# A change to a kernel

A Trainium2 kernel in raw Bass. Each change is traced through the code before it is run; then its result is given, and at the end why.

## The inputs

From the reference program:

~~~python
kernel_name = 'mk_lm_tower_d1_tok_ids768_r4_43e9fb'
~~~

The reference program's inputs, by name, type and shape:

~~~text
x: int32 [64, 128]
L0_tok_weight: float32 [50257, 192]
L0_attn_gate1: float32 []
L0_attn_in_proj_w: float32 [1030, 192]
L0_attn_conv_w: float32 [640, 4]
L0_attn_conv_b: float32 [640]
L0_attn_dt_bias: float32 [6]
L0_attn_A_log: float32 [6]
L0_attn_D: float32 [6]
L0_attn_norm_w: float32 [384]
L0_attn_out_proj_w: float32 [192, 384]
L0_ffn_Wsc: float32 [192, 4]
L0_ffn_bsc: float32 [4]
L0_ffn_W1c: float32 [4, 192, 768]
L0_ffn_b1c: float32 [4, 768]
L0_ffn_W2c: float32 [4, 768, 192]
L0_ffn_b2c: float32 [4, 192]
L0_ffn_Wsu: float32 [192, 4]
L0_ffn_bsu: float32 [4]
L0_ffn_W1u: float32 [4, 192, 768]
L0_ffn_b1u: float32 [4, 768]
L0_ffn_W2u: float32 [4, 768, 192]
L0_ffn_b2u: float32 [4, 192]
~~~

## The kernel

This version passes the check below. Parts that the changes do not touch are left out, as marked.

~~~python
from contextlib import ExitStack
import concourse.bass as bass
from concourse import mybir
F32 = mybir.dt.float32
I32 = mybir.dt.int32
BF16 = mybir.dt.bfloat16
ALU = mybir.AluOpType
ACT = mybir.ActivationFunctionType
AX = mybir.AxisListType
ds = bass.ds
P = 128
SEQS, L = 64, 128
NT = SEQS * L
D = 192
DB = D - P
GS = 4
NG = SEQS // GS
GL = GS * L
INNER, STATE, TAPS, HD = 384, 128, 4, 64
HEADS = INNER // HD
XBC = INNER + 2 * STATE
XT, ZT = XBC // P, INNER // P
PROJ = 2 * INNER + 2 * STATE + HEADS
# ... lines 24 to 26 left out
NE = 4
CAP = NT // NE
LIST = NT
NLIST = NE * LIST + P
DUMMY = NT
UT = 4
TL = UT * P
# ... lines 34 to 47 stand in the diff
def wait_apart(eng, sem, value, marks):
    if not (isinstance(value, int) and value <= 0):
        eng.wait_ge(sem, value)
        if not isinstance(value, int):
            eng.sem_inc(marks, 1)
class Chain:
    def __init__(self, eng, sem, turn, steps):
        self.eng, self.sem, self.base, self.steps, self.n = eng, sem, turn * steps, steps, 0
    def __call__(self, ins, marks=None):
        self.n += 1
        ins.then_inc(self.sem, 1)
        if marks is None:
            self.eng.wait_ge(self.sem, self.base + self.n)
        else:
            wait_apart(self.eng, self.sem, self.base + self.n, marks)
    def end(self):
        assert self.n == self.steps, (self.n, self.steps)
def stages(i, u):
    it = 4 * i + u
# ... lines 67 to 72 stand in the diff
    with eng.Fori(1, NG // 4) as i:
        for u in range(4):
            body(i, u)
    for u in range(4):
        body(NG // 4, u)
def build(nc, A, out):
    with ExitStack() as ctx:
        def sb(name, shape, dt=F32, c=ctx):
            return c.enter_context(nc.sbuf_tensor(name, shape, dt))
        def sem(name):
            return ctx.enter_context(nc.semaphore(name))
# ... lines 84 to 86 left out
        list_c = nc.dram_tensor("list_c", [NLIST, 1], I32, kind="Internal").ap()
        list_u = nc.dram_tensor("list_u", [NLIST, 1], I32, kind="Internal").ap()
        out_rows = out.rearrange("b l c -> (b l) c")
        ident = sb("ident", [P, P])
        ones = sb("ones", [P, P])
# ... lines 92 to 95 left out
        fill = sb("fill", [P, NLIST // P], I32)
# ... lines 97 to 99 left out
        w4 = sb("w4", [P, NE])
# ... lines 101 to 113 left out
        iota = sb("iota", [1, TT[0] + 1])
        base_e = sb("base_e", [1, NE])
        a = ctx.enter_context(ExitStack())
        win_a, win_b = sb("win_a", [P, PROJ], c=a), sb("win_b", [DB, PROJ], c=a)
# ... lines 118 to 126 stand in the diff
        xn = sb("xn", [P, GS, D], c=a)
        hx = sb("hx", [P, 4, GS, D], c=a)
        q1 = sb("q1", [P, 3, GS], c=a)
        st1, mv1 = sb("st1", [P, GS, 6], c=a), sb("mv1", [P, GS, 2], c=a)
        ve1, rstd1 = sb("ve1", [P, 2, GS], c=a), sb("rstd1", [P, 2, GS], c=a)
        xt_a, xt_b = sb("xt_a", [P, 2, GL], c=a), sb("xt_b", [DB, 2, GL], c=a)
        xbc = sb("xbc", [P, 2, XT, GL], c=a)
        zs = sb("zs", [P, 2, ZT, GL], c=a)
        dtr, dab, dtu = (sb(n, [P, 2, GS, HEADS], c=a) for n in ("dtr", "dab", "dtu"))
# ... lines 136 to 138 left out
        dec = sb("dec", [P, 2, HEADS, P], c=a)
        mix = sb("mix", [P, 2, HEADS, P], c=a)
        cbm = sb("cbm", [P, P], c=a)
        xd = sb("xd", [P, 2, INNER], c=a)
        ybuf = sb("ybuf", [P, 2, ZT, GL], c=a)
        ysq = sb("ysq", [P, ZT, GL], c=a)
        ms, rs = sb("ms", [P, GS], c=a), sb("rs", [P, GS], c=a)
        hr = sb("hr", [P, 2, GS, 2 * D], c=a)
# ... lines 147 to 153 stand in the diff
        dest = sb("dest", [P, GS], c=a)
        desti, toki = sb("desti", [P, 2, GS], I32, c=a), sb("toki", [P, 2, GS], I32, c=a)
        a.close()
        w1a_u = sb("w1a_u", [P, NE * F])
        w1b_u = sb("w1b_u", [P, NE * FH])
        w2s_u = sb("w2s_u", [P, NE * FC * D])
        b1s_u, b2s_u = sb("b1s_u", [P, NE * FC]), sb("b2s_u", [P, NE * D])
# ... lines 161 to 169 left out
        og = sb("og", [P, UT, D])
# ... lines 171 to 173 left out
        NC = NE * SEQS + NE
        cnt_a, cnt_b, ones_b, lt_b = (sb(n, [P, w], BF16) for n, w in (("cnt_a", NC), ("cnt_b", NC), ("ones_b", P), ("lt_b", P)))
        ht = sb("ht", [P, 2, F])
        osb = sb("osb", [P, UT, D])
# ... lines 178 to 184 stand in the diff
        s_gath = [sem(f"gathered{p}") for p in range(2)]
        s_ve, s_rstd, s_xn, s_hx = sem("var1"), sem("rstd1_s"), sem("xn_s"), sem("hx_s")
        s_tr1, s_xt = sem("transposed1"), sem("xt_s")
# ... lines 188 to 203 stand in the diff
        s_su = [sem(f"listed_u{p}") for p in range(2)]
        s_dts, s_free = sem("dt_values"), sem("stage_a_done")
        marks_dve, marks_pe, marks_pool, marks_act, marks_sp = (
            sem(f"marks_{n}") for n in ("dve", "pe", "pool", "act", "sp"))
# ... lines 208 to 214 stand in the diff
        f_w, f_c, f_t, f_x, f_m1, f_ge, f_m2, f_r, f_o = (of_both(n) for n in (
            "turn_weights", "tile_ids_copied",
            "tile_transposed", "tile_x", "tile_hidden_product", "tile_gelu", "tile_out_product", "tile_rest", "tile_out"))
        f_id, f_g, f_s = ([[sem(f"{n}{m}_{u}") for u in range(UT)] for m in range(2)]
                          for n in ("tile_ids", "tile_gathered", "tile_scattered"))
        s_first = sem("first_mixture_done")
# ... lines 221 to 229 left out
        def load_biases(eng, to, names, done):
            for dst_, name in zip(to, names):
                eng.dma_start(dst_[:, :], A[name]).then_inc(done, 16)
        def load_expert(eng, e, to, names, done):
# ... lines 234 to 236 left out
            for n in range(2):
                eng.dma_start(w1b_[n * DB:(n + 1) * DB, ds(e * FH, FH)],
                              w1[ds(e, 1), P:D, n * FH:(n + 1) * FH].rearrange("e p f -> p (e f)")).then_inc(done, 16)
            eng.dma_start(w2_[:, ds(e * FC * D, FC * D)].rearrange("p (c n) -> p c n", c=FC),
                          w2[ds(e, 1), :, :].rearrange("e (c p) n -> p (e c) n", p=P)).then_inc(done, 16)
        def experts_sp(sp, m):
            sp.wait_ge(s_tab, m + 1)
            if m == 0:
                sp.wait_ge(s_fill, 32)
                for p in range(2):
                    sp.wait_ge(s_sc[p], FILLED + 64 * (NG // 2))
# ... lines 248 to 252 left out
            def body(i, u, t):
                row = sp.value_load(turn_of[m][0:1, 0, ds(i, 1)], min_val=0, max_val=NLIST - TL)
                wait_apart(sp, f_c[m], UT * (i - 1) + u + 1, marks_sp)
                wait_apart(sp, f_g[m][u], 16 * (m + 1) * i, marks_sp)
                sp.dma_start(ids[:, u, :], lists[ds(row + u * P, P), :]).then_inc(f_id[m][u], 16)
            turn(0, body)
            turns(sp, m, body)
        @block.sync
        def _(sp):
            sp.dma_start(xids[:, 0:SEQS], A["x_t"]).then_inc(s_ids, 16)
            for dst_, src in (
# ... lines 264 to 273 stand in the diff
            sp.wait_ge(s_const, 1)
            sp.dma_start(list_u.rearrange("(p n) o -> p (n o)", p=P), fill[:, :]).then_inc(s_fill, 16)
            sp.dma_start(hr_dram[NT:NT + P, :], zrow[:, :]).then_inc(s_fill, 16)
            sp.wait_ge(s_xn, 1)
            load_biases(sp, (b1s, b2s), ("b1c", "b2c"), s_wc)
            for e in range(NE):
                load_expert(sp, e, (w1a, w1b, w2s), ("w1c", "w2c"), s_wc)
            def body(i, u):
                g = stages(i, u)[3]
                if g is not None:
                    sp.wait_ge(s_xn2, g + 1)
                    sp.dma_start(hr_by_seq[:, ds(GS * g, GS), :], hr[:, (u + 1) % 2, :, :]).then_inc(s_st[(u + 1) % 2], 16)
# ... lines 286 to 289 left out
        def _(pool):
            chain = [0]
            def link(ins):
                chain[0] += 1
                ins.then_inc(c_pool, 1)
                pool.wait_ge(c_pool, chain[0])
# ... lines 296 to 299 left out
            nc.gpsimd.iota(tok[:, :], pattern=[[L, SEQS]], base=0, channel_multiplier=1)
            link(nc.gpsimd.memset(ones[:, :], 1.0))
            for t_, off, mul, pat in ((le, 0, -1, 1), (lt, -1, -1, 1), (gt, -1, 1, -1)):
                nc.gpsimd.affine_select(out=t_[:, :], in_=ones[:, :], compare_op=ALU.is_ge, fill=0.0, base=off,
                                        pattern=[[pat, P]], channel_multiplier=mul)
            link(nc.gpsimd.affine_select(out=ident[:, :], in_=ones[:, :], compare_op=ALU.is_equal, fill=0.0, base=0,
# ... lines 306 to 318 stand in the diff
                wait_apart(pool, s_ve, g - 1, marks_pool)
                nc.gpsimd.tensor_copy(gidx[:, p, :], xids[:, ds(GS * g, GS)]).then_inc(s_idx, 1)
                wait_apart(pool, s_idx, g + 1, marks_pool)
                for j in range(GS):
                    nc.gpsimd.indirect_dma_start(
                        out=gath[:, p, j, :], out_offset=None, in_=A["table"][:, :],
                        in_offset=bass.IndirectOffsetOnAxis(ap=gidx[:, p, j:j + 1], axis=0)).then_inc(s_gath[p], 16)
            def body(i, u):
                g1, g2, g3, g4, g5 = stages(i, u)
                def seg_left(g, p, j):
                    wait_apart(pool, s_dt, g + 1, marks_pool)
                    wait_apart(pool, s_sg, GS * g + j - 1, marks_pool)
                    nc.gpsimd.tensor_tensor(seg_l[:, j % 2, :, :], le[:, :].unsqueeze(1).broadcast_to([P, HEADS, P]),
                                            dta[:, p, j, :].unsqueeze(2).broadcast_to([P, HEADS, P]),
                                            ALU.mult).then_inc(s_sl, 1)
                def gate_y(j):
                    if g3 is None:
                        return
                    p, js = u % 2, slice(j * L, (j + 1) * L)
                    if j == 0:
                        wait_apart(pool, s_z, g3 + 1, marks_pool)
# ... lines 340 to 350 stand in the diff
                if g4 is not None:
                    wait_apart(pool, s_ms, g4 + 1, marks_pool)
                    nc.gpsimd.tensor_tensor(rs[:, :], ms[:, :], neghalf[:, :], ALU.pow).then_inc(s_rs, 1)
                if g3 is not None:
                    seg_left(g3, u % 2, 3)
                if g1 is not None:
                    wait_apart(pool, s_ve, g1 + 1, marks_pool)
                    nc.gpsimd.tensor_tensor(rstd1[:, u % 2, :], ve1[:, u % 2, :], neghalf[:, :], ALU.pow).then_inc(s_rstd, 1)
                    first = isinstance(g1, int) and g1 == 0
                    wait_apart(pool, s_rstd, g1 + 1, marks_pool)
                    wait_apart(pool, s_tr1, 2 * g1, marks_pool)
# ... lines 362 to 369 left out
                if g1 is not None:
                    wait_apart(pool, s_xn, g1 + 1, marks_pool)
                    wait_apart(pool, s_h1, 2 * (g1 - 3), marks_pool)
# ... lines 373 to 376 left out
                if g4 is not None:
                    wait_apart(pool, s_ve2, g4 + 1, marks_pool)
                    nc.gpsimd.tensor_tensor(rstd2[:, :], ve2[:, :], neghalf[:, :], ALU.pow).then_inc(s_rstd2, 1)
                    wait_apart(pool, s_rstd2, g4 + 1, marks_pool)
                    nc.gpsimd.tensor_tensor(nm2[:, :], mv2[:, :, 0], rstd2[:, :], ALU.mult).then_inc(s_nm2, 1)
                    wait_apart(pool, s_nm2, g4 + 1, marks_pool)
                    nc.gpsimd.tensor_scalar(nm2[:, :], nm2[:, :], -1.0, 1.0, ALU.mult, ALU.mult).then_inc(s_nr2, 1)
                gate_y(3)
                if g2 is not None:
                    seg_left(g2, (u + 1) % 2, 1)
                if g5 is not None:
                    p = u % 2
                    wait_apart(pool, s_dest, CREDIT + g5 + 1, marks_pool)
                    for j in range(GS):
                        nc.gpsimd.indirect_dma_start(
# ... lines 392 to 397 stand in the diff
            pipeline(pool, body)
            def list_dropped(i, p, half):
                g = 2 * i + p
                if half == 0:
                    wait_apart(pool, s_su[p], 64 * i, marks_pool)
                    nc.gpsimd.tensor_copy(slot4[:, p, :], slot_u[:, ds(GS * g, GS)])
                    nc.gpsimd.tensor_copy(tok4[:, p, :], tok[:, ds(GS * g, GS)]).then_inc(s_s4, 1)
                    wait_apart(pool, s_s4, g + 1, marks_pool)
# ... lines 406 to 410 left out
            def experts(m):
                def gather_tile(i, u, t):
                    wait_apart(pool, f_id[m][u], 16 * (i + 1), marks_pool)
                    wait_apart(pool, f_r[m], t - UT + 1, marks_pool)
                    wait_apart(pool, f_t[m], t - UT + 1, marks_pool)
                    nc.gpsimd.indirect_dma_start(
                        out=xg[:, u, :], out_offset=None, in_=hr_dram[:, :],
                        in_offset=bass.IndirectOffsetOnAxis(ap=ids[:, u, :], axis=0)).then_inc(f_g[m][u], 16)
# ... lines 419 to 423 left out
                def scatter_tile(u, t):
                    wait_apart(pool, f_o[m], t + 1, marks_pool)
                    wait_apart(pool, f_c[m], t + 1, marks_pool)
# ... lines 427 to 470 left out
        def _(act):
# ... lines 472 to 474 left out
            def body(i, u):
                g1, g2, g3, g4, g5 = stages(i, u)
                def decays(j):
# ... lines 478 to 482 left out
                    nc.scalar.activation(dec[:, j % 2, 3:6, :], sg1[:, 0:3 * P].rearrange("p (h s) -> p h s", h=3),
                                         ACT.Exp).then_inc(s_e, 1)
                def start(m):
# ... lines 486 to 488 left out
                    if m == 0:
                        wait(act, s_y2, GS * (g2 - 1))
                    act.wait_ge(s_mm, (XT + ZT) * g2 + m + 1)
                    if m < XT:
                        nc.scalar.activation(xbc[:, p, m, :], mm[m % 2][:, :], ACT.Identity, bias=cb[:, m:m + 1],
                                             scale=cw[:, m, TAPS - 1:TAPS]).then_inc(s_ci, 1)
                    elif m == XT:
                        nc.scalar.copy(zs[:, p, m - XT, :], mm[m % 2][:, :]).then_inc(s_zc, 1)
                    else:
                        nc.scalar.activation(zs[:, p, m - XT, :], mm[m % 2][:, :], ACT.Silu).then_inc(s_zc, 1)
                def silus():
# ... lines 500 to 502 left out
                    act.wait_ge(s_cv, XT * (g2 + 1))
                    nc.scalar.activation(xbc[:, p, :, :], xbc[:, p, :, :], ACT.Silu).then_inc(s_xbc, 1)
                    act.wait_ge(s_zc, ZT * g2 + 1)
                    nc.scalar.activation(zs[:, p, 0, :], zs[:, p, 0, :], ACT.Silu).then_inc(s_z, 1)
                def from_tp(g, k, half):
                    rows = (P, DB)[half]
                    if g is None:
# ... lines 510 to 537 stand in the diff
                    act.wait_ge(s_d, CREDIT + g5 + 1)
                    wait(act, s_oh, CREDIT + g5)
                    nc.scalar.activation(el[:, :, :, :], dl[:, :, :, :], ACT.Exp).then_inc(s_el, 1)
# ... lines 541 to 547 left out
                if g4 is not None:
                    p = (u + 1) % 2
                    act.wait_ge(s_nr2, g4 + 1)
                    for j in range(GS):
                        last = nc.scalar.activation(hr[:, p, j, D:2 * D], hr[:, p, j, 0:D], ACT.Identity,
                                                    bias=nm2[:, j:j + 1], scale=rstd2[:, j:j + 1])
                    last.then_inc(s_xn2, 1)
            pipeline(act, body)
            def experts(m):
                b1_ = (b1s, b1s_u)[m]
                def copy_x(T, u):
                    act.wait_ge(f_t[m], T + 1)
                    wait(act, f_m1[m], T - 1)
# ... lines 561 to 564 left out
                def gelus(T, u, e):
                    wait(act, f_m2[m], T - 1)
                    wait_apart(act, f_m1[m], T + 1, marks_act)
# ... lines 568 to 596 left out
        def _(pe):
            mmul = nc.tensor.matmul
            pe.wait_ge(s_const, 1)
            pe.wait_ge(s_wa, n_wa)
            pe.wait_ge(s_prep, 1)
            def body(i, u):
                g1, g2, g3, g4, g5 = stages(i, u)
                def cap(v):
                    return min(v, NG) if isinstance(v, int) else v
# ... lines 606 to 613 left out
                def cbx(j):
                    if g3 is None:
                        return
                    p, js = u % 2, slice(j * L, (j + 1) * L)
# ... lines 618 to 623 left out
                def y(j):
                    if g3 is None:
                        return
                    pe.wait_ge(s_m, GS * g3 + j + 1)
                    wait(pe, s_yd, GS * g3 + j)
                    for h in range(HEADS):
                        r = (h % 2) * HD
# ... lines 631 to 651 stand in the diff
                    p = (u + 1) % 2
                    if m < 2:
                        wait(pe, s_zc, ZT * (g2 - 1) + m + 2)
                    elif m - 2 < XT:
                        pe.wait_ge(s_cv, XT * g2 + m - 1)
                    else:
                        pe.wait_ge(s_zc, ZT * g2 + m - 1 - XT)
# ... lines 659 to 684 stand in the diff
                                        ybuf[:, (u + 1) % 2, c, (2 * q + j) * L:(2 * q + j + 1) * L],
                                        wo[:, c, :], start=(c == 0), stop=(c == ZT - 1))
                    last.then_inc(s_o, 1)
                def to_tp(g, k, half):
                    if g is None:
                        return
                    rows, c0 = (P, DB)[half], half * P
                    if half == 0:
                        pe.wait_ge((s_xn, s_xn2)[k - 1], g + 1)
# ... lines 694 to 732 stand in the diff
                to_tp(g5, 2, 1)
# ... lines 734 to 743 stand in the diff
                project(4)
                cbx(2)
                out_product(0)
# ... lines 747 to 750 left out
                out_product(1)
# ... lines 752 to 759 left out
            mmul(yb[:, 0:NE], ones[:, :], acc[:, 0, :], start=True, stop=True).then_inc(s_cnt, 1)
            def experts(m):
                w2_ = (w2s, w2s_u)[m]
                def transpose_x(i, u, T):
                    pe.wait_ge(f_g[m][u], 16 * (m + 1) * (i + 1))
                    wait(pe, f_x[m], T)
                    nc.tensor.transpose(tp[:, 0:P], xg[:, u, D:D + P], ident[:, :])
                    nc.tensor.transpose(tp[0:DB, P:2 * P], xg[:, u, D + P:2 * D], ident[:, :]).then_inc(f_t[m], 1)
                def hidden_product(i, u, T):
                    if u == 0:
                        pe.wait_ge(f_w[m], i + 1)
                    pe.wait_ge(f_x[m], T + 1)
                    wait(pe, f_ge[m], T - 1)
# ... lines 773 to 781 left out
                def out_product(i, u, T):
# ... lines 783 to 814 left out
        def _(dve):
            v = nc.vector
            ts, tt, stt = v.tensor_scalar, v.tensor_tensor, v.scalar_tensor_tensor
            n_setup = [0]
            def link(ins):
                n_setup[0] += 1
                ins.then_inc(c_setup, 1)
                dve.wait_ge(c_setup, n_setup[0])
# ... lines 823 to 850 left out
            def body(i, u):
                g1, g2, g3, g4, g5 = stages(i, u)
# ... lines 853 to 855 left out
                r8 = lambda t_: t_[:, :, :, :].rearrange("p j r e -> p (j r) e")
                b8 = lambda t_: t_[:, :, :].rearrange("p j r -> p (j r)").unsqueeze(2).broadcast_to([P, GS * 2, NE])
                def clip():
# ... lines 859 to 862 left out
                    for j in range(GS):
                        last = ts(h0[:, j, :], h0[:, j, :], -QMAX, q1[:, 1, j:j + 1], ALU.max, ALU.mult)
# ... lines 865 to 867 left out
                    if isinstance(g1, int) and g1 == 0:
                        dve.wait_ge(s_rstd, 1)
                        for j in range(GS):
# ... lines 871 to 883 stand in the diff
                        op0=ALU.mult, op1=ALU.max).then_inc(s_dab, 1)
                def steps_softplus():
                    if g2 is None:
                        return
                    p, link = (u + 1) % 2, chains["soft"]
                    flat = lambda t_: t_.rearrange("p j h -> p (j h)")
                    U, DTR, DTS = flat(dtu[:, p, :, :]), flat(dtr[:, p, :, :]), flat(dts[:, p, :, :])
                    S1, S2, S3 = flat(sp1[:, :, :]), flat(sp2[:, :, :]), flat(sp3[:, :, :])
                    dve.wait_ge(s_u, g2 + 1)
# ... lines 893 to 903 left out
                    tt(DTS, S3, S2, ALU.add).then_inc(s_dts, 1)
                    dve.wait_ge(s_dts, g2 + 1)
                    tt(dta[:, p, :, :], dts[:, p, :, :], nega[:, :].unsqueeze(1).broadcast_to([P, GS, HEADS]),
                       ALU.mult).then_inc(s_dt, 1)
                def conv(m):
                    if g2 is None:
                        return
                    p, link = (u + 1) % 2, chains["tap"]
                    dve.wait_ge(s_ci, XT * g2 + m + 1)
                    src = mm[m % 2][:, :].rearrange("p (j t) -> p j t", j=GS)
                    dst_ = xbc[:, p, m, :].rearrange("p (j t) -> p j t", j=GS)
                    for back in range(1, TAPS):
                        ins = stt(out=dst_[:, :, back:L], in0=src[:, :, 0:L - back],
                                  scalar=cw[:, m, TAPS - 1 - back:TAPS - back], in1=dst_[:, :, back:L],
                                  op0=ALU.mult, op1=ALU.add)
                        if back < TAPS - 1:
                            link(ins)
                    ins.then_inc(s_cv, 1)
                def weights(j):
# ... lines 923 to 929 left out
                    tt(xd[:, j % 2, :].rearrange("p (h n) -> p h n", h=HEADS),
                       cx[:, P:4 * P].rearrange("p (h n) -> p h n", h=HEADS),
                       dts[:, p, j, :].unsqueeze(2).broadcast_to([P, HEADS, HD]), ALU.mult).then_inc(s_xd, 1)
# ... lines 933 to 935 left out
                def y(j):
                    if g3 is None:
                        return
                    p, js = u % 2, slice(j * L, (j + 1) * L)
                    if j == 0:
                        wait(dve, s_o, 2 * (g3 - 1))
                    dve.wait_ge(s_yp, GS * g3 + j + 1)
                    for c in range(ZT):
                        last = stt(out=ybuf[:, p, c, js], in0=xbc[:, p, c, js], scalar=dskip[:, c:c + 1],
                                   in1=yb[:, c * P:(c + 1) * P], op0=ALU.mult, op1=ALU.add)
                    last.then_inc(s_yd, 1)
# ... lines 947 to 954 stand in the diff
                    p = (u + 1) % 2
                    if q == 0:
                        dve.wait_ge(s_rs, g4 + 1)
                        dve.wait_ge(s_hx, g4 + 1)
                        wait(dve, s_st[p], CREDIT + 16 * earlier(i, u, 3))
                    dve.wait_ge(s_o, 2 * g4 + q + 1)
# ... lines 961 to 964 left out
                    last.then_inc(s_h1, 1)
                def stats2():
                    if g4 is None:
                        return
                    dve.wait_ge(s_h1, 2 * g4 + 2)
                    norm_stats(lambda j: hr[:, (u + 1) % 2, j, 0:D], st2, mv2, ve2[:, :], chains["h1"]).then_inc(s_ve2, 1)
                    chains["h1"].end()
                def logits():
# ... lines 973 to 985 stand in the diff
                        return
                    link = chains["pick2"]
                    dve.wait_ge(s_el, CREDIT + g5 + 1)
                    wait(dve, s_dest, CREDIT + g5)
                    link(v.tensor_reduce(e8[:, :, :], el[:, :, :, :], AX.X, ALU.max))
                    v.tensor_reduce(s8[:, :, :], el[:, :, :, :], AX.X, ALU.add)
                    link(tt(r8(pk), r8(el), b8(e8), ALU.is_equal))
# ... lines 993 to 1003 left out
                    ins.then_inc(s_oh, 1)
                def places():
                    if g5 is None:
                        return
                    p, link = u % 2, chains["pick2"]
                    dve.wait_ge(s_pf, g5 + 1)
                    link(tt(dst[:, :, :], misc[:, PFC:PFC + GS * NE].rearrange("p (j e) -> p j e", j=GS), oh[:, :, 0, :],
                            ALU.mult))
                    link(v.tensor_reduce(dest[:, :], dst[:, :, :], AX.X, ALU.add))
                    link.end()
                    wait(dve, s_sc[p], FILLED + 64 * earlier(i, u, 4))
# ... lines 1015 to 1033 stand in the diff
                pick()
                y(2)
                residual(1)
                weights(3)
# ... lines 1038 to 1047 left out
            def link(ins):
                nf[0] += 1
                ins.then_inc(c_find, 1)
                dve.wait_ge(c_find, nf[0])
            dve.wait_ge(s_dest, CREDIT + NG)
# ... lines 1053 to 1159 left out
            def experts(m):
                b2_ = (b2s, b2s_u)[m]
                def body(i, u, t):
# ... lines 1163 to 1166 left out
                    tt(osb[:, u, :], rest, b2_[:, ds(e * D, D)], ALU.add).then_inc(f_r[m], 1)
# ... lines 1168 to 1171 left out
                    tt(osb[:, u, :], outp[u % 2][:, 0:D], osb[:, u, :], ALU.add).then_inc(f_o[m], 1)
# ... lines 1173 to 1190 left out
                    turn(0, body)
                    turns(dve, m, body)
            experts(0)
            dve.wait_ge(s_tab, 2)
# ... lines 1195 to 1202 stand in the diff
    import numpy as np
    import concourse.bacc as bacc
# ... lines 1205 to 1219 stand in the diff
        "w1c": L0_ffn_W1c, "w2c": L0_ffn_W2c, "b1c": by_part(L0_ffn_b1c), "b2c": rows(L0_ffn_b2c),
        "w1u": L0_ffn_W1u, "w2u": L0_ffn_W2u, "b1u": by_part(L0_ffn_b1u), "b2u": rows(L0_ffn_b2u),
    }
    nc = bacc.Bacc("TRN2", target_bir_lowering=False, num_devices=1)
    arrays, args = {}, {}
    for name in _INS:
        arrays[f"in_{name}_dram"] = np.ascontiguousarray(a[name])
# ... lines 1227 to 1232 left out
~~~

## The check

Each version is built for the chip and then run in the instruction-level simulator with its race detector on. The run must end, and the outputs must be finite and agree with the reference within bounds. A version can fail by a data race, a semaphore race, a deadlock, NaN or inf, wrong values, a read of memory that it has not written, or a refusal by the build. The simulator fills memory that was never written with NaN and refuses most reads of bytes that still belong to an earlier tile.

## Change 1, to the kernel above

~~~diff
--- before.py
+++ after.py
@@ -34,14 +34,16 @@
 TT = (NT // TL + NE, (NT - CAP) // TL + NE)
 TS = NT // TL
 BITS = 28
+R8, MSR, DTR = 0, 2 * NE, 2 * NE + 1
 SEARCH = BITS // UT
 LISTING = SEARCH + 2
 CREDIT = 1
+SW = 32
 FILLED = 16
 MAGIC = 12582912.0
 QMAX, QEPS, LNEPS = 127.0, 1e-8, 1e-5
 NO_SLOT = 40000.0
-STEPS = dict(quant=4, clip=4, tap=10, dt0=1, soft=12, ssd=4, h1=2, pick1=2, pick2=11, find=6)
+STEPS = dict(quant=4, clip=4, tap=10, dt0=1, soft=12, ssd=4, h1=2, pick1=1, pick2=11, find=6)
 def wait(eng, sem, value):
     if not (isinstance(value, int) and value <= 0):
         eng.wait_ge(sem, value)
@@ -67,6 +69,9 @@
     return [it - k if not isinstance(it, int) or 0 <= it - k < NG else None for k in range(5)]
 def earlier(i, u, k):
     return 2 * i + (u - k) // 2
+def side_turn(i, u):
+    it = 4 * i + u
+    return it - 1 if not isinstance(it, int) or it >= 1 else None
 def pipeline(eng, body):
     for u in range(4):
         body(0, u)
@@ -118,9 +123,11 @@
         cw, cb = sb("cw", [P, XT, TAPS], c=a), sb("cb", [P, XT], c=a)
         wo = sb("wo", [P, ZT, D], c=a)
         nw, dskip = sb("nw", [P, ZT], c=a), sb("dskip", [P, ZT], c=a)
-        dtb, nega = sb("dtb", [P, HEADS], c=a), sb("nega", [P, HEADS], c=a)
+        nega = sb("nega", [P, HEADS], c=a)
         gate = sb("gate", [P, 1], c=a)
-        wr_a, wr_b, rb = sb("wr_a", [P, 2 * NE], c=a), sb("wr_b", [DB, 2 * NE], c=a), sb("rb", [P, 2 * NE], c=a)
+        wr_a, wr_b = sb("wr_a", [P, SW], c=a), sb("wr_b", [DB, SW], c=a)
+        wd_a, wd_b, wq = sb("wd_a", [P, SW], c=a), sb("wd_b", [DB, SW], c=a), sb("wq", [P, SW], c=a)
+        side_c, side_s = sb("side_c", [P, 2], c=a), sb("side_s", [P, P], c=a)
         gidx = sb("gidx", [P, 2, GS], I32, c=a)
         gath = sb("gath", [P, 2, GS, D], c=a)
         h0 = sb("h0", [P, GS, D], c=a)
@@ -147,7 +154,7 @@
         st2, mv2 = sb("st2", [P, GS, 6], c=a), sb("mv2", [P, GS, 2], c=a)
         ve2, rstd2, nm2 = (sb(n, [P, GS], c=a) for n in ("ve2", "rstd2", "nm2"))
         x2t_a, x2t_b = sb("x2t_a", [P, GL], c=a), sb("x2t_b", [DB, GL], c=a)
-        lg, dl, el, pk = (sb(n, [P, GS, 2, NE], c=a) for n in ("lg", "dl", "el", "pk"))
+        dl, el, pk = (sb(n, [P, GS, 2, NE], c=a) for n in ("dl", "el", "pk"))
         oh = sb("oh", [P, GS, 2, NE], c=a)
         m8, e8, s8 = (sb(n, [P, GS, 2], c=a) for n in ("m8", "e8", "s8"))
         dst = sb("dst", [P, GS, NE], c=a)
@@ -178,7 +185,7 @@
         tp, mm0, mm1, sg0, sg1, cx, yb, misc = (bank(n) for n in ("tp", "mm0", "mm1", "sg0", "sg1", "cx", "yb", "misc"))
         mm = [mm0, mm1]
         hid, outp = ((mm0, mm1), (sg0, sg1)), (cx, yb)
-        DTC, SQC, RTC, PFC, OUTC = 0, 32, 64, 96, 128
+        PFC, OUTC = 0, 128
         s_ids, s_wa, s_wc, s_wu, s_fill = sem("token_ids"), sem("weights_a"), sem("weights_c"), sem("weights_u"), sem("lists_filled")
         s_const, s_prep, s_pe_, s_sig = sem("constants"), sem("prepared"), sem("exp_a_log"), sem("exp_gate")
         s_idx = sem("gather_index")
@@ -188,16 +195,17 @@
         s_mm, s_ci, s_cv, s_xbc, s_z = sem("projected"), sem("conv_started"), sem("conv_done"), sem("xbc_s"), sem("z_s")
         s_zc = sem("z_copied")
         s_nm2, s_nr2 = sem("mean_times_rstd"), sem("shift2_s")
-        s_dtp, s_dab, s_u, s_dt = sem("dt_projected"), sem("dt_abs"), sem("dt_exp"), sem("dt_s")
+        s_dab, s_u, s_dt = sem("dt_abs"), sem("dt_exp"), sem("dt_s")
+        s_side, s_sdc, s_sdt = sem("side_products"), sem("side_copied"), sem("side_transposed")
         s_sl, s_sg, s_e, s_cx, s_xd, s_m, s_yp, s_yd, s_y2 = (sem(n) for n in (
             "seg_left", "seg_sums", "decays", "cb_and_x", "xd_s", "mixed", "y_product", "y_read", "y_gated"))
-        s_sq, s_sqa, s_ssq, s_ms, s_rs, s_o, s_h1, s_ve2, s_rstd2, s_xn2 = (sem(n) for n in (
-            "y_squared", "y_squares_added", "y_sums", "mean_square", "rms", "out_product", "h1_s", "var2", "rstd2_s", "xn2_s"))
-        s_tr2, s_x2t, s_rt, s_d, s_el, s_oh, s_pf, s_dest = (sem(n) for n in (
-            "transposed2", "x2t_s", "routers", "logits", "router_exp", "one_hot", "prefixes", "dest_s"))
+        s_sq, s_ms, s_rs, s_o, s_h1, s_ve2, s_rstd2, s_xn2 = (sem(n) for n in (
+            "y_squared", "mean_square", "rms", "out_product", "h1_s", "var2", "rstd2_s", "xn2_s"))
+        s_tr2, s_x2t, s_d, s_el, s_oh, s_pf, s_dest = (sem(n) for n in (
+            "transposed2", "x2t_s", "logits", "router_exp", "one_hot", "prefixes", "dest_s"))
         s_st = [sem(f"stored{p}") for p in range(2)]
         s_sc = [sem(f"listed{p}") for p in range(2)]
-        c_pool, c_sqa = sem("pool_chain"), sem("chain_squares")
+        c_pool = sem("pool_chain")
         ch = {n: sem(f"chain_{n}") for n in STEPS}
         s_cmp, s_cnt, s_tab, s_slot = sem("compared"), sem("counted"), sem("tiles_listed"), sem("slots_found")
         s_s4 = sem("slot_copied")
@@ -208,7 +216,7 @@
         c_setup, c_find = sem("chain_setup"), sem("chain_lists")
         block = ctx.enter_context(nc.Block())
         hr_by_seq = hr_dram[0:NT, :].rearrange("(b l) c -> l b c", l=L)
-        n_wa = 16 * 16
+        n_wa = 16 * 18
         n_w = 16 * (2 + 4 * NE)
         def of_both(name):
             return [sem(f"{name}{m}") for m in range(2)]
@@ -264,10 +272,12 @@
                 (win_a[:, :], A["w_in"][0:P, :]), (win_b[:, :], A["w_in"][P:D, :]),
                 (cw[:, :, :], A["conv_w"].rearrange("(m p) k -> p m k", p=P)),
                 (cb[:, :], A["conv_b"]),
-                (dtb[:, :], A["dt_bias"]), (nega[:, :], A["a_log"]), (dskip[:, :], A["d_skip"]),
+                (nega[:, :], A["a_log"]), (dskip[:, :], A["d_skip"]),
                 (nw[:, :], A["norm_w"]), (gate[:, :], A["gate"]),
                 (wo[:, :, :], A["w_out"].rearrange("(m p) n -> p m n", p=P)),
-                (wr_a[:, :], A["w_route"][0:P, :]), (wr_b[:, :], A["w_route"][P:D, :]), (rb[:, :], A["b_route"]),
+                (wr_a[:, :], A["w_route"][0:P, :]), (wr_b[:, :], A["w_route"][P:D, :]),
+                (wd_a[:, :], A["w_dt"][0:P, :]), (wd_b[:, :], A["w_dt"][P:D, :]),
+                (wq[:, :], A["w_sq"]), (side_c[:, :], A["side_c"]),
                 (w4[:, :], A["w4"]), (iota[:, :], A["iota"]), (base_e[:, :], A["base_e"]),
             ):
                 sp.dma_start(dst_, src).then_inc(s_wa, 16)
@@ -306,13 +316,10 @@
                                          pattern=[[-1, P]], channel_multiplier=1))
             for e in range(NE):
                 last = nc.gpsimd.memset(acc[:, 0, e:e + 1], float(e * LIST // P))
-            for s_ in (s_oh, s_el, s_dest, s_rt, s_x2t, s_d, *s_st):
+            for s_ in (s_oh, s_el, s_dest, s_x2t, s_d, *s_st):
                 pool.sem_inc(s_, CREDIT)
             last.then_inc(s_const, 1)
             pool.wait_ge(s_const, 1)
-            for p in range(2):
-                half = slice(p * (P // 2), (p + 1) * (P // 2))
-                nc.gpsimd.dma_start(list_c.rearrange("(p n) o -> p (n o)", p=P)[half, :], fill[half, :]).then_inc(s_sc[p], 16)
             pool.wait_ge(s_ids, 16)
             def gather(g, u):
                 p = u % 2
@@ -340,11 +347,6 @@
                         wait_apart(pool, s_zc, ZT * (g3 + 1), marks_pool)
                     wait_apart(pool, s_yd, GS * g3 + j + 1, marks_pool)
                     nc.gpsimd.tensor_tensor(ybuf[:, p, :, js], ybuf[:, p, :, js], zs[:, p, :, js], ALU.mult).then_inc(s_y2, 1)
-                if g4 is not None:
-                    wait_apart(pool, s_sq, g4 + 1, marks_pool)
-                    nc.gpsimd.tensor_tensor(ysq[:, 0, :], ysq[:, 0, :], ysq[:, 1, :], ALU.add).then_inc(c_sqa, 1)
-                    wait_apart(pool, c_sqa, g4 + 1, marks_pool)
-                    nc.gpsimd.tensor_tensor(ysq[:, 0, :], ysq[:, 0, :], ysq[:, 2, :], ALU.add).then_inc(s_sqa, 1)
                 if g3 is not None:
                     seg_left(g3, u % 2, 2)
                 gate_y(0)
@@ -392,6 +394,9 @@
                             out=list_c[:, :], out_offset=bass.IndirectOffsetOnAxis(ap=desti[:, p, j:j + 1], axis=0),
                             in_=toki[:, p, j:j + 1], in_offset=None).then_inc(s_sc[p], 16)
             gather(0, 0)
+            for p in range(2):
+                half = slice(p * (P // 2), (p + 1) * (P // 2))
+                nc.gpsimd.dma_start(list_c.rearrange("(p n) o -> p (n o)", p=P)[half, :], fill[half, :]).then_inc(s_sc[p], 16)
             for p in range(2):
                 pool.wait_ge(s_sc[p], FILLED)
             pool.wait_ge(s_fill, 32)
@@ -510,28 +515,37 @@
                         return
                     if k == 2:
                         act.wait_ge(s_tr2, 2 * g + half + 1)
-                        wait(act, s_rt, CREDIT + g)
+                        wait(act, s_side, side_turn(i, u))
                         nc.scalar.copy((x2t_a, x2t_b)[half][:, :], tp[0:rows, :]).then_inc(s_x2t, 1)
                     else:
                         act.wait_ge(s_tr1, 2 * g + half + 1)
                         wait(act, s_mm, (XT + ZT) * (g - 1))
                         nc.scalar.copy((xt_a, xt_b)[half][:, u % 2, :], tp[0:rows, :]).then_inc(s_xt, 1)
+                def copy_side():
+                    t = side_turn(i, u)
+                    if t is None:
+                        return
+                    act.wait_ge(s_side, t + 1)
+                    wait(act, s_sdt, t)
+                    nc.scalar.activation(side_s[:, :], tp[:, 0:P], ACT.Identity, bias=side_c[:, 0:1],
+                                         scale=side_c[:, 1:2]).then_inc(s_sdc, 1)
                 decays(0)
-                if g2 is not None:
-                    act.wait_ge(s_dab, g2 + 1)
-                    nc.scalar.activation(dtu[:, (u + 1) % 2, :, :], dab[:, (u + 1) % 2, :, :], ACT.Exp,
-                                         scale=-1.0).then_inc(s_u, 1)
                 start(0)
                 from_tp(g5, 2, 0)
                 from_tp(g5, 2, 1)
                 if g4 is not None:
                     act.wait_ge(s_y2, GS * (g4 + 1))
-                    wait(act, s_ssq, g4)
+                    wait(act, s_side, side_turn(i, u))
                     nc.scalar.activation(ysq[:, :, :], ybuf[:, (u + 1) % 2, :, :], ACT.Square).then_inc(s_sq, 1)
                 start(1)
                 decays(1)
+                copy_side()
                 start(2)
                 start(3)
+                if g2 is not None:
+                    act.wait_ge(s_dab, g2 + 1)
+                    nc.scalar.activation(dtu[:, (u + 1) % 2, :, :], dab[:, (u + 1) % 2, :, :], ACT.Exp,
+                                         scale=-1.0).then_inc(s_u, 1)
                 decays(2)
                 start(4)
                 if g5 is not None:
@@ -631,21 +645,38 @@
                         last = mmul(yb[r:r + HD, (h // 2) * P:(h // 2 + 1) * P], xd[:, j % 2, h * HD:(h + 1) * HD],
                                     mix[:, j % 2, h, :], start=True, stop=True)
                     last.then_inc(s_yp, 1)
-                def dt():
-                    if g2 is None:
-                        return
-                    p = (u + 1) % 2
-                    pe.wait_ge(s_xt, 2 * (g2 + 1))
-                    wait(pe, s_dab, g2)
-                    wait(pe, s_h1, 2 * (g2 - 2))
-                    if not (isinstance(g2, int) and g2 < 4):
-                        pe.wait_ge(s_dest, CREDIT + g2 - 3)
-                    for j in range(GS):
-                        o = misc[:, DTC + j * HEADS:DTC + (j + 1) * HEADS]
-                        js = slice(j * L, (j + 1) * L)
-                        mmul(o, xt_a[:, p, js], win_a[:, PROJ - HEADS:PROJ], start=True, stop=False)
-                        last = mmul(o, xt_b[:, p, js], win_b[:, PROJ - HEADS:PROJ], start=False, stop=True)
-                    last.then_inc(s_dtp, 1)
+                def side():
+                    t = side_turn(i, u)
+                    if t is None:
+                        return
+                    parts = []
+                    if g2 is not None:
+                        pe.wait_ge(s_xt, 2 * (g2 + 1))
+                        parts += [(wd_a[:, :], xt_a[:, (u + 1) % 2, :]), (wd_b[:, :], xt_b[:, (u + 1) % 2, :])]
+                    if g4 is not None:
+                        pe.wait_ge(s_sq, g4 + 1)
+                        parts += [(wq[:, :], ysq[:, c, :]) for c in range(ZT)]
+                    if g5 is not None:
+                        pe.wait_ge(s_x2t, CREDIT + 2 * g5 + 2)
+                        parts += [(wr_a[:, :], x2t_a[:, :]), (wr_b[:, :], x2t_b[:, :])]
+                    for n, (weights_, rows) in enumerate(parts):
+                        for j in range(GS):
+                            last = mmul(tp[j * SW:(j + 1) * SW, 0:P], weights_, rows[:, j * L:(j + 1) * L],
+                                        start=(n == 0), stop=(n == len(parts) - 1))
+                    last.then_inc(s_side, 1)
+                def side_back():
+                    t = side_turn(i, u)
+                    if t is None:
+                        return
+                    pe.wait_ge(s_sdc, t + 1)
+                    wait(pe, s_dab, cap(t))
+                    if not (isinstance(t, int) and t < 3):
+                        wait(pe, s_ms, cap(t - 2))
+                        wait(pe, s_h1, 2 * cap(t - 2))
+                    if not (isinstance(t, int) and t < 4):
+                        pe.wait_ge(s_d, CREDIT + t - 3)
+                        pe.wait_ge(s_dest, CREDIT + t - 3)
+                    nc.tensor.transpose(misc[:, 0:P], side_s[:, :], ident[:, :]).then_inc(s_sdt, 1)
                 def project(m):
                     if g2 is None:
                         return
@@ -659,26 +690,15 @@
                     c0 = INNER + m * P if m < XT else (m - XT) * P
                     mmul(mm[m % 2][:, :], win_a[:, c0:c0 + P], xt_a[:, p, :], start=True, stop=False)
                     mmul(mm[m % 2][:, :], win_b[:, c0:c0 + P], xt_b[:, p, :], start=False, stop=True).then_inc(s_mm, 1)
-                def sums():
-                    if g4 is None:
-                        return
-                    pe.wait_ge(s_sqa, g4 + 1)
-                    wait(pe, s_ms, g4)
-                    wait(pe, s_dab, cap(g4 + 2))
-                    wait(pe, s_h1, 2 * g4)
-                    if not (isinstance(g4, int) and g4 == 0):
-                        pe.wait_ge(s_dest, CREDIT + g4 - 1)
-                    for j in range(GS):
-                        last = mmul(misc[:, SQC + j:SQC + j + 1], ysq[:, 0, j * L:(j + 1) * L], ones[:, 0:1],
-                                    start=True, stop=True)
-                    last.then_inc(s_ssq, 1)
                 def out_product(q):
                     if g4 is None:
                         return
                     wait(pe, s_h1, 2 * g4 + q)
                     if q == 0:
                         pe.wait_ge(s_ms, g4 + 1)
-                        wait(pe, s_d, CREDIT + g4)
+                        wait(pe, s_dab, cap(g4 + 3))
+                        if not (isinstance(g4, int) and g4 < 1):
+                            pe.wait_ge(s_d, CREDIT + g4)
                     for j in range(2):
                         for c in range(ZT):
                             last = mmul(misc[:, OUTC + j * D:OUTC + (j + 1) * D],
@@ -694,39 +714,29 @@
                         if k == 2:
                             wait(pe, s_x2t, CREDIT + 2 * g)
                             wait(pe, s_xt, 2 * (min(g + 4, NG) if isinstance(g, int) else g + 4))
+                            wait(pe, s_sdc, side_turn(i, u))
                         else:
                             wait(pe, s_xt, 2 * g)
                             wait(pe, s_x2t, CREDIT + 2 * (g - 3))
+                            if side_turn(i, u) is not None:
+                                pe.wait_ge(s_sdc, side_turn(i, u) + 1)
                     else:
                         wait_apart(pe, (s_xt, s_x2t)[k - 1], (0, CREDIT)[k - 1] + 2 * g + 1, marks_pe)
                     for j in range(GS):
                         src = xn[:, j, c0:c0 + rows] if k == 1 else hr[:, u % 2, j, D + c0:D + c0 + rows]
                         last = nc.tensor.transpose(tp[0:rows, j * L:(j + 1) * L], src, ident[:, :])
                     last.then_inc((s_tr1, s_tr2)[k - 1], 1)
-                def routers():
-                    if g5 is None:
-                        return
-                    pe.wait_ge(s_x2t, CREDIT + 2 * g5 + 2)
-                    wait(pe, s_d, CREDIT + g5)
-                    wait(pe, s_dab, cap(g5 + 3))
-                    wait(pe, s_ms, cap(g5 + 2))
-                    wait(pe, s_h1, 2 * cap(g5 + 1))
-                    wait(pe, s_dest, CREDIT + g5)
-                    for j in range(GS):
-                        o = misc[:, RTC + j * 2 * NE:RTC + (j + 1) * 2 * NE]
-                        mmul(o, x2t_a[:, j * L:(j + 1) * L], wr_a[:, :], start=True, stop=False)
-                        last = mmul(o, x2t_b[:, j * L:(j + 1) * L], wr_b[:, :], start=False, stop=True)
-                    last.then_inc(s_rt, 1)
                 def prefixes():
                     if g5 is None:
                         return
                     pe.wait_ge(s_oh, CREDIT + g5 + 1)
                     wait(pe, s_dest, CREDIT + g5)
+                    wait(pe, s_ms, cap(g5 + 2))
+                    wait(pe, s_dab, cap(g5 + 4))
                     wait(pe, s_h1, 2 * cap(g5 + 2))
                     mmul(misc[:, PFC:PFC + GS * NE], lt[:, :], oh[:, :, 0, :], start=True, stop=False)
                     mmul(misc[:, PFC:PFC + GS * NE], ones[:, :], acc[:, 0:GS, :], start=False, stop=True).then_inc(s_pf, 1)
                 seg(0)
-                dt()
                 project(0)
                 to_tp(g5, 2, 0)
                 cbx(0)
@@ -734,10 +744,10 @@
                 project(1)
                 seg(1)
                 y(0)
-                sums()
+                side()
                 project(2)
                 cbx(1)
-                routers()
+                side_back()
                 project(3)
                 seg(2)
                 y(1)
@@ -871,13 +881,14 @@
                             last = ts(xn[:, j, :], h0[:, j, :], mv1[:, j, 0:1], rstd1[:, p, j:j + 1],
                                       ALU.subtract, ALU.mult)
                         last.then_inc(s_xn, 1)
+                def of_side(row, n):
+                    return misc[:, 0:P].rearrange("p (j r) -> p j r", j=GS)[:, :, row:row + n]
                 def steps_abs():
                     if g2 is None:
                         return
                     p, link = (u + 1) % 2, chains["dt0"]
-                    dve.wait_ge(s_dtp, g2 + 1)
-                    link(tt(dtr[:, p, :, :], misc[:, DTC:DTC + GS * HEADS].rearrange("p (j h) -> p j h", j=GS),
-                            dtb[:, :].unsqueeze(1).broadcast_to([P, GS, HEADS]), ALU.add))
+                    dve.wait_ge(s_sdt, side_turn(i, u) + 1)
+                    link(v.tensor_copy(dtr[:, p, :, :], of_side(DTR, HEADS)))
                     link.end()
                     x_ = dtr[:, p, :, :].rearrange("p j h -> p (j h)")
                     stt(out=dab[:, p, :, :].rearrange("p j h -> p (j h)"), in0=x_, scalar=-1.0, in1=x_,
@@ -947,8 +958,8 @@
                 def mean_square():
                     if g4 is None:
                         return
-                    dve.wait_ge(s_ssq, g4 + 1)
-                    ts(ms[:, :], misc[:, SQC:SQC + GS], 1.0 / INNER, LNEPS, ALU.mult, ALU.add).then_inc(s_ms, 1)
+                    dve.wait_ge(s_sdt, side_turn(i, u) + 1)
+                    v.tensor_copy(ms[:, :], misc[:, 0:P].rearrange("p (j r) -> p j r", j=GS)[:, :, MSR]).then_inc(s_ms, 1)
                 def residual(q):
                     if g4 is None:
                         return
@@ -973,13 +984,12 @@
                     if g5 is None:
                         return
                     link = chains["pick1"]
-                    dve.wait_ge(s_rt, CREDIT + g5 + 1)
+                    dve.wait_ge(s_sdt, side_turn(i, u) + 1)
                     wait(dve, s_el, CREDIT + g5)
-                    link(tt(lg[:, :, :, :].rearrange("p j r e -> p j (r e)"),
-                            misc[:, RTC:RTC + GS * 2 * NE].rearrange("p (j n) -> p j n", j=GS),
-                            rb[:, :].unsqueeze(1).broadcast_to([P, GS, 2 * NE]), ALU.add))
-                    link(v.tensor_reduce(m8[:, :, :], lg[:, :, :, :], AX.X, ALU.max))
-                    tt(r8(dl), r8(lg), b8(m8), ALU.subtract).then_inc(s_d, 1)
+                    lg = of_side(R8, 2 * NE).rearrange("p j (r e) -> p j r e", r=2)
+                    link(v.tensor_reduce(m8[:, :, :], lg, AX.X, ALU.max))
+                    tt(dl[:, :, :, :], lg, m8[:, :, :].unsqueeze(3).broadcast_to([P, GS, 2, NE]),
+                       ALU.subtract).then_inc(s_d, 1)
                     link.end()
                 def pick():
                     if g5 is None:
@@ -1015,19 +1025,19 @@
                     v.tensor_copy(acc[:, 0, :], acc[:, GS, :])
                     v.tensor_copy(desti[:, p, :], dest[:, :])
                     v.tensor_copy(toki[:, p, :], tok[:, ds(GS * g5, GS)]).then_inc(s_dest, 1)
-                steps_abs()
                 conv(0)
                 weights(0)
                 clip()
                 conv(1)
                 y(0)
-                mean_square()
                 conv(2)
                 weights(1)
+                mean_square()
+                steps_abs()
+                logits()
+                conv(3)
+                y(1)
                 steps_softplus()
-                conv(3)
-                logits()
-                y(1)
                 conv(4)
                 weights(2)
                 residual(0)
@@ -1195,8 +1205,8 @@
             dve.wait_ge(s_wu, n_w)
             dve.wait_ge(s_first, 1)
             experts(1)
-_INS = ["x_t", "table", "w_in", "conv_w", "conv_b", "dt_bias", "a_log", "d_skip", "norm_w", "gate", "w_out",
-        "w_route", "b_route", "w4", "iota", "base_e", "w1c", "w2c", "b1c", "b2c", "w1u", "w2u", "b1u", "b2u"]
+_INS = ["x_t", "table", "w_in", "conv_w", "conv_b", "a_log", "d_skip", "norm_w", "gate", "w_out",
+        "w_route", "w_dt", "w_sq", "side_c", "w4", "iota", "base_e", "w1c", "w2c", "b1c", "b2c", "w1u", "w2u", "b1u", "b2u"]
 def kernel(x, L0_tok_weight, L0_attn_gate1, L0_attn_in_proj_w, L0_attn_conv_w, L0_attn_conv_b, L0_attn_dt_bias,
            L0_attn_A_log, L0_attn_D, L0_attn_norm_w, L0_attn_out_proj_w, L0_ffn_Wsc, L0_ffn_bsc, L0_ffn_W1c, L0_ffn_b1c,
            L0_ffn_W2c, L0_ffn_b2c, L0_ffn_Wsu, L0_ffn_bsu, L0_ffn_W1u, L0_ffn_b1u, L0_ffn_W2u, L0_ffn_b2u):
@@ -1205,15 +1215,26 @@
     from concourse.bass_utils import run_bass_kernel_spmd as run
     def rows(v):
         return np.broadcast_to(np.asarray(v).reshape(1, -1), (P, np.asarray(v).size))
+    def zeros(shape):
+        return np.zeros(shape, np.float32)
+    def columns(*parts):
+        return np.concatenate([block for _, block in parts], axis=1)
     def by_part(b):
         return np.asarray(b).reshape(NE * FC, P).T
     a = {
         "x_t": np.asarray(x).T, "table": L0_tok_weight, "w_in": np.asarray(L0_attn_in_proj_w).T, "conv_w": L0_attn_conv_w,
-        "conv_b": np.asarray(L0_attn_conv_b).reshape(XT, P).T, "dt_bias": rows(L0_attn_dt_bias), "a_log": rows(L0_attn_A_log),
+        "conv_b": np.asarray(L0_attn_conv_b).reshape(XT, P).T, "a_log": rows(L0_attn_A_log),
         "d_skip": np.repeat(np.asarray(L0_attn_D), HD).reshape(ZT, P).T, "norm_w": np.asarray(L0_attn_norm_w).reshape(ZT, P).T,
         "gate": rows(L0_attn_gate1), "w_out": np.asarray(L0_attn_out_proj_w).T,
-        "w_route": np.concatenate([L0_ffn_Wsc, L0_ffn_Wsu], axis=1),
-        "b_route": rows(np.concatenate([L0_ffn_bsc, L0_ffn_bsu])),
+        "w_route": columns((R8, np.concatenate([L0_ffn_Wsc, L0_ffn_Wsu], axis=1)), (MSR, zeros((D, SW - MSR)))),
+        "w_dt": columns((R8, zeros((D, DTR))), (DTR, np.asarray(L0_attn_in_proj_w).T[:, PROJ - HEADS:]),
+                        (DTR + HEADS, zeros((D, SW - DTR - HEADS)))),
+        "w_sq": columns((R8, zeros((P, MSR))), (MSR, np.ones((P, 1), np.float32)), (DTR, zeros((P, SW - DTR)))),
+        "side_c": np.stack([
+            np.tile(np.concatenate([L0_ffn_bsc, L0_ffn_bsu, np.full(1, LNEPS, np.float32), L0_attn_dt_bias,
+                                    zeros(SW - DTR - HEADS)]), GS),
+            np.tile(np.concatenate([np.ones(MSR, np.float32), np.full(1, 1.0 / INNER, np.float32),
+                                    np.ones(SW - DTR, np.float32)]), GS)], axis=1),
         "w4": np.broadcast_to(np.arange(NE, 0, -1, dtype=np.float32), (P, NE)),
         "iota": np.arange(TT[0] + 1, dtype=np.float32).reshape(1, TT[0] + 1),
         "base_e": (np.arange(NE) * LIST).astype(np.float32).reshape(1, NE),
~~~

### Trace

1. The diff, in order.
- Constants: `R8, MSR, DTR` = 0, 8, 9; `SW` = 32; `pick1` goes from 2 to 1. `side_turn` gives it-1.
- SBUF: `dtb`, `rb`, `lg` go; `wr_a`/`wr_b` widen to 32; `wd_a`, `wd_b`, `wq`, `side_c`, `side_s` are new.
- PSUM: `DTC`, `SQC`, `RTC` go; `PFC` moves to 0; `OUTC` stays 128.
- Semaphores: `s_dtp`, `s_sqa`, `s_ssq`, `s_rt`, `c_sqa` go; `s_side`, `s_sdc`, `s_sdt` come. `n_wa` = 16*18.
- SP: changed load list. Pool: no `s_rt` credit, `list_c` fill after `gather(0, 0)`, squares no longer added.
- ACT: `copy_side`; `dtu` Exp moved after `start(3)`; new guards on `x2t` and `ysq`.
- PE: `dt`, `sums`, `routers` become `side` and `side_back`; guards change in `out_product`, `to_tp`, `prefixes`.
- DVE: three readers take their values from `misc[:, 0:P]`, in a new order.
- Host: new packed weight, bias and scale arrays.

2. Load count. The list is win_a, win_b, cw, cb, nega, dskip, nw, gate, wo, wr_a, wr_b, wd_a, wd_b, wq, side_c, w4, iota, base_e: 18 transfers, 288 = `16 * 18`. PE waits for `n_wa` before its body. ACT's setup wait is in lines 472 to 474, left out; ACT's first read of `side_c` also follows `s_side`, which PE posts only after that `n_wa` wait, so it is ordered.

3. Host shapes. `w_route` is 8+24 = 32 wide; `w_dt` is 9+6+17 = 32; `w_sq` is 8+1+23 = 32. The bias column is (4+4+1+6+17)*4 = 128 and the scale (8+1+23)*4 = 128. Row 8 gets sum/384 + LNEPS, which equals the old `ts`. Rows 9 to 14 get dt + bias. Rows 0 to 7 get logits + bias. The values agree.

4. Does `DTR` in `steps_softplus` shadow the constant? It is assigned only inside that function; `steps_abs` is a sibling and reads the module name. No clash.

5. Product form. `mmul(tp[j * SW:(j + 1) * SW, 0:P], weights_, rows[...], start=(n == 0), ...)` has K = 128 or 64, M = 32, N = 128, with output partitions at 0/32/64/96. Four groups are open in one bank at once, with n outer. Would the start for j=3 erase the bits of j=0? The Trainium skill's PSUM page says the zero region is bank × written quadrants, and groups in different quadrants are independent. Each j owns one quadrant. All operands start at partition 0, so the row tile is not split between positions. Legal column tiles include 96.

6. Missing parts. At it=1, t=0 and only g2 is present: the parts are wd_a and wd_b. `start` falls on wd_a, whose zero columns write 0 to rows 0 to 8 and 15 to 31. All 128 partitions × 128 columns of `tp` are written before `copy_side` reads them. At it=19 only g5=15 is present: wr_a and wr_b. At every it from 1 to 19 at least one of g2 (it 1..16) or g5 (it 4..19) exists, so `last` is defined.

7. `tp` hazards. Earlier contents are g5's two halves and the previous turn's g1 halves. `side` waits `s_x2t >= CREDIT + 2*g5 + 2` and, with g2, `s_xt >= 2*(g2+1)`. At it=1..3 the second covers; at it=17..19 `to_tp` k=2 already waited for `s_xt` 32. After `side`, the k=1 transpose waits `s_sdc` t+1, and next turn's k=2 waits `s_sdc` at its own t, which is the same count. The place of the k=1 calls is in left-out lines; the printed body has none before `side`, and a place after it is consistent with the t+1 wait.

8. Operands of `side`. ACT rewrites `x2t` and `ysq` only after `s_side >= t`, meaning the previous turn's side product finished. `xt` slot g-2 is rewritten after `s_mm >= 8*(g-1)`; the side product of g-2 stands before `project(2)` of that turn, and the TensorE page says matmuls complete in program order. Closed.

9. `side_s`: ACT waits `s_side` t+1 and `s_sdt` t; PE waits `s_sdc` t+1. One writer and one reader alternate.

10. `misc` hazards at a middle turn, it=8: t=7, g2=7, g3=6, g4=5, g5=4. `side_back` waits `s_dab` 7, `s_ms` 5, `s_h1` 10, `s_d` 1+4, `s_dest` 1+4: exactly everything of turn 7. DVE reads after `s_sdt` 8. `out_product(0)` waits `s_ms` 6, `s_dab` 8, `s_d` 1+5: all three readers of this turn. `prefixes` overwrites columns 0 to 15 now that `PFC` is 0; it waits `s_oh` 6, `s_ms` 6, `s_dab` 8, `s_h1` 12. The pick follows logits on DVE, so no reader remains. Bank sharing with PE is ordered as well.

11. Ends. At it=3, t=2: the `t < 3` branch skips ms and h1, correct since g4=0 is the first; `g4 < 1` skips `s_d`. At it=4, t=3 (first loop trip, or register-held): `s_d` and `s_dest` wait for 1, met by the credit; `s_ms` 1 and `s_h1` 2 come from turn 3. At it=19, t=18: `cap` gives dab 16, ms 16, h1 32; `s_d` 16 and `s_dest` 16 are reached at it=18. `prefixes` caps likewise. No unreachable value.

12. Cycle test within a turn. DVE `conv(2)` needs ACT `start(2)`, after `copy_side`, after PE `side`. PE `side` stands after `y(0)`, needing DVE `weights(0)`, and after `project(1)`, needing earlier-turn copies. `s_sq` comes from ACT before `start(1)` and needs last turn's `gate_y(3)`. No loop there.
DVE `mean_square` needs `side_back`, after `cbx(1)`; cbx(1) follows `weights(0)`. ACT's Exp waits `s_dab`, after DVE `conv(2)` and `weights(1)`; those need `start(2)` and `decays(1)`, both earlier on ACT. DVE `y(1)` needs PE `seg(2)`, whose left operand Pool makes before it waits for `s_ms`. `steps_softplus` needs `s_u`, issued after `start(3)`, which needs `project(3)`, which needs `conv(1)`. All resolve.

13. Is the later `s_dt` harmful? Pool's printed `seg_left(g2, ...)` call stands near its turn's end, after `gate_y(3)`; DVE reaches softplus after `y(1)`, which waits on nothing from there.

14. DVE operands. `of_side` gives [P, 4, n] with step 32. `lg` is three free dims (4, 2, 4), steps 32, 4, 1, in PSUM; `m8` is in SBUF, so only one PSUM input. Read without the partition dim, a 3-D pattern carries it. The `pick1` chain links once, and `dt0` once, matching STEPS. `ms` is overwritten only after the earlier `residual` waited `s_rs`.

15. Pool fill. The `list_c` fill follows `s_const`, and the waits for `FILLED` still come before scatters. Its source `fill` is not touched by `gather(0, 0)`. Removing the `s_rt` credit goes with removing every printed `s_rt` wait.

16. SBUF grows by under 1 KiB per partition; the total cannot be formed with allocations left out. Whether left-out pick lines name `lg` cannot be seen; printed ones use `el`, `pk`, `e8`.

17. Weighing. The riskiest new access is the transpose into `misc[:, 0:P]` over prefix columns and three readers; it closes on `side_back`'s waits for `s_dab`, `s_ms`, `s_h1`, `s_d`, `s_dest`. The next is the four interleaved groups in `tp`, closed by the quadrant rule. No fault is met; the forecast is a pass, with residual risk in the left-out lines.

Verdict before the run: it passes the check (chance of passing: 83 in 100).

### Result

The version failed with a data race.

~~~text
RaceCondition: Single-core race (core 0)
WRITE(xt_b) without proper synchronization with prior op READ(xt_b) which is PE instruction #12, but this WRITE is only synchronized with PE instructions through #8.
Prior Instruction I-4328 :  PE Matmult out=[dt.float32@mm1_set:[[512, 128], [1, 512]]] in=[dt.float32@xt_b_set:[[1024, 64], [1, 512]], dt.float32@win_b_set+512:[[1030, 64], [1, 128]]] start_tensor_calc=False stop_tensor_calc=True tile_size=(64, 128) tile_position=(0, 0)  update:S[projected]++1
Current Instruction I-2207 : ACT TensorCopy wait:S[transposed1]>=2 out=[dt.float32@xt_b_set:[[1024, 64], [1, 512]]] in=[dt.float32@tp_set:[[512, 64], [1, 512]]]  update:S[xt_s]++1
~~~

## Trying a fix

ACT's `xt_b` write, waiting for `transposed1` 2, is the half-1 copy of g=0. PE #12 reads slot 0 with `win_b` offset 512: the second matmul of `project(1)`, g2=0. Counting PE instructions: eight transposes, #1 to #8; `project(0)`, #9 and #10; `project(1)`, #11 and #12. The copy is ordered behind #8 only, and nothing holds PE for it: `to_tp` waits for `s_xt` 2g+1, the half-0 copy. The removed `dt()` stood before `project(0)` and held the missing `s_xt >= 2 * (g2 + 1)`. The change moved that wait into `side()`, behind `project(1)`; step 12 assumed the copies. #10 has the same slip. The repair must wait before #9, so `project`, at m=0, is the place; this covers every turn, with `side()` unchanged.

~~~diff
--- before.py
+++ after.py
@@ -682,4 +682,6 @@
                         return
                     p = (u + 1) % 2
+                    if m == 0:
+                        pe.wait_ge(s_xt, 2 * (g2 + 1))
                     if m < 2:
                         wait(pe, s_zc, ZT * (g2 - 1) + m + 2)
~~~

Both `xt` copies of g2 are now complete before `project(0)` reads them, and program order covers the later projections. ACT makes both copies from the previous turn's transposes, and the old `dt()` waited for the same count at the same place, so no cycle should arise. The later wait in `side()` is merely redundant. The remaining risk is a second race hidden by this early stop, in `tp`, `misc` or a left-out line; a pass is expected. Chance of passing: 84 in 100.

The patched version passed the check.

The run confirms that with the wait ahead of `project(0)` the check passes; the patched version was not run on a chip. The patch cures the fault. It restores the wait at the place where `dt()` held it, and keeps the rest of the change. The wait left in `side()` asks for a count already reached, so it could go. One sentence of the try is too strict: the wait need not come before #9. That matmul reads `xt_a`, and PE has already waited for its copy, the half-0 one, with `s_xt` at 2g+1 before the half-1 transposes. The first read without a wait is #10, which reads `xt_b`, so a wait between #9 and #10 would also order the reads.

## Why change 1 failed

The rule that decides the case is in the Trainium skill's overview page: engines run in parallel and synchronise only through semaphores. Before the change, `pe.wait_ge(s_xt, 2 * (g2 + 1))` in `dt()` protected every later read of `xt_a` and `xt_b` in the turn, since PE issues in order. At it=1 the other waits vanish: `wait` on `s_zc` gets -1 and 0. A chip can be harmed, since the matmul can read `xt_b` before it is filled (not run).

The trace in hindsight. Step 1 recorded that `dt` became `side`, but no step listed the waits that left with `dt()` or asked which later readers relied on them.

Step 7 counted `s_xt >= 2*(g2+1)` inside `side` only as protection for `tp`. Step 8 checked only the overwriting of an `xt` slot, never its first read.

Step 12 rightly says that `project(1)` needs "earlier-turn copies", but it took for granted that a wait secures them: at it=1 the waits of `project(0)` and `project(1)` ask for no copy at all.

Running `project` by hand at it=1, with g2=0 in the printed `m < 2` branch, would have shown the missing wait. Step 17 is false where it says "No fault is met": it weighed only `misc` and `tp`, and the fault is in `xt_b`. The `misc` counts of steps 10 and 11 hold on recount.

To carry over. When a block is removed or moved later on an in-order engine, list each wait in it and check every instruction now issued ahead of that wait for reads or writes it used to protect, starting with the first trip, where other waits vanish at values of zero or less.
